# A change to a kernel

A Trainium2 kernel in raw Bass. Each change is traced through the code before it is run; then its result is given, and at the end why.

## The inputs

The reference program's inputs, by name, type and shape:

~~~text
x: float32 [2, 256, 512]
ctx_4096: float32 [2, 512, 512]
mask_1x1xSxS2_ff0: float32 [1, 1, 256, 512]
g_xattn: float32 [2]
g_ffn: float32 [2]
L0_xattn_Wq: float32 [4096, 512]
L0_xattn_Wk: float32 [1024, 512]
L0_xattn_Wv: float32 [1024, 512]
L0_xattn_Wo: float32 [512, 4096]
L0_xattn_q_norm_w: float32 [128]
L0_xattn_k_norm_w: float32 [128]
L0_ffn_W0: bfloat16 [1792, 512]
L0_ffn_bias0: bfloat16 [1792]
L0_ffn_W1: bfloat16 [512, 1792]
L0_ffn_bias1: bfloat16 [512]
L1_xattn_Wq: float32 [1536, 512]
L1_xattn_Wk: float32 [384, 512]
L1_xattn_Wv: float32 [384, 512]
L1_xattn_Wo: float32 [512, 1536]
L1_ffn_c1_w: float32 [16, 512]
L1_ffn_c2_w: float32 [1792, 16]
L1_ffn_w1: float32 [1792, 512]
L1_ffn_w2t: float32 [1792, 512]
~~~

## The kernel

This version passes the check below. Parts that the changes do not touch are left out, as marked.

~~~python
from contextlib import ExitStack
import concourse.bass as bass
from concourse import mybir
ALU = mybir.AluOpType
ACT = mybir.ActivationFunctionType
AX = mybir.AxisListType
F32 = mybir.dt.float32
F32R = mybir.dt.float32r
BF16 = mybir.dt.bfloat16
I32 = mybir.dt.int32
P = 128
BATCH, SEQ, DM, CTX = 2, 256, 512, 512
TOK = BATCH * SEQ
TT = TOK // P
KT = DM // P
CT = CTX // P
EPS = 1e-5
GRP = 4
KVH0, HD0 = 8, 128
KVH1, HD1 = 4, 96
KEYS1 = CTX + SEQ
KT1 = KEYS1 // P
SCALE0, SCALE1 = HD0 ** -0.5, HD1 ** -0.5
TILES = BATCH * GRP * (SEQ // P)
UNITS = TILES // 4
PIECES, FIRST, RAW_SLOTS, RAW = 10, 6, 2, 512
FF, RANK, SPARSE = 1792, 16, 32
FT = FF // P
NB = 4
FB = FF // NB
# ... lines 31 to 35 left out
def made(n, credit=0):
    return n + 1 + credit
def reuse(n):
    return n + 1
def place(j):
    return j // 8, j // 4 % 2 * 2 + j // 2 % 2, j % 2
def build(nc, x_in, ctxT, mask, gates, w0, q_norm, k_norm, ffn_w0, ffn_w1, ffn_b0, ffn_b1,
          w1_qkv, w1_o, c1T, c2T, w1_w2, out):
    with ExitStack() as ctx:
        def sb(name, shape, dt):
            return ctx.enter_context(nc.sbuf_tensor(name, shape, dt))
        def sem(name):
            return ctx.enter_context(nc.semaphore(name))
        pairs = sb("pairs", [P, 41472], F32R)
        plain = sb("plain", [P, 11136], F32)
        ident = sb("ident", [P, P], F32)
        small = sb("small", [P, 256], F32)
        psum = ctx.enter_context(nc.psum_tensor("psum", [P, 8, 512], F32))
        def pair(at, n, parts=P):
            return pairs[0:parts, at:at + n], pairs[0:parts, at + n:at + 2 * n]
        def cut(pr, pattern, **kw):
            return tuple(v.rearrange(pattern, **kw) for v in pr)
        def of(pr, *index):
            return tuple(v[index] for v in pr)
        ALL = slice(None)
        SCR = 3072 + RAW_SLOTS * RAW
        x_sb = plain[:, 0:2048].rearrange("p (t d) -> p t d", t=TT)
        nmask = plain[:, 2048:3072].rearrange("p (t k) -> p t k", t=SEQ // P)
        raw = plain[:, 3072:SCR].rearrange("p (s n) -> p s n", s=RAW_SLOTS)
        xn = plain[:, SCR:SCR + 2048].rearrange("p (t d) -> p t d", t=TT)
# ... lines 66 to 73 left out
        xnT_p = cut(pair(8192, 2048), "p (k n) -> p k n", k=KT)
# ... lines 75 to 78 left out
        q0_p = cut(pair(22528, 2048), "p (h n) -> p h n", h=GRP)
        k0_p = cut(pair(26624, 1024), "p (b n) -> p b n", b=BATCH)
        v0_p = cut(pair(28672, 1024), "p (t n) -> p t n", t=2 * CT)
        pt0_p = cut(pair(30720, 2048), "p (k n) -> p k n", k=CT)
        ot0_p = [cut(pair(34816 + 2048 * b, 1024), "p (h n) -> p h n", h=GRP) for b in range(BATCH)]
        wkv1_f, wq1_f, wo1_f = pair(12288, 768), pair(13824, 1536), pair(16896, 2048, HD1)
        wkv1_p = cut(wkv1_f, "p (k n) -> p k n", k=KT)
        wq1_p = cut(wq1_f, "p (k n) -> p k n", k=KT)
        wo1_p = cut(wo1_f, "p (h n) -> p h n", h=GRP)
        q1_p = cut(pair(20992, 2048, HD1), "p (h n) -> p h n", h=GRP)
        k1_p = cut(pair(25088, 1536, HD1), "p (b n) -> p b n", b=BATCH)
        v1_p = cut(pair(28160, 1152), "p (t n) -> p t n", t=2 * KT1)
        pt1_p = cut(pair(30464, 3072), "p (k n) -> p k n", k=KT1)
        ot1_p = [cut(pair(36608 + 2048 * b, 1024, HD1), "p (h n) -> p h n", h=GRP) for b in range(BATCH)]
        up_p = cut(pair(8192, 7168), "p (k n) -> p k n", k=KT)
# ... lines 94 to 102 stand in the diff
        w_a, w_b = plain[:, 7680:8704], plain[:, 8704:9728]
        w_raw16 = plain[:, 9728:10240].bitcast(BF16)
        w_slot = [w_a, w_b]
        bias0 = plain[:, 9728:10624].bitcast(BF16)
# ... lines 107 to 115 stand in the diff
        at = [0]
# ... lines 117 to 121 left out
        var_eps, rstd, minus_half = cols(8), cols(8), cols(8)
# ... lines 123 to 130 left out
        block_max = cols(BLOCKS := FF // SPARSE)
        x_loaded, mask_loaded, bias_loaded, stored = (sem(n) for n in ("x_loaded", "mask_loaded", "bias_loaded", "stored"))
        cols_loaded, rank_loaded = sem("cols_loaded"), sem("rank_loaded")
        w16_loaded, w_stored, store_turn = sem("w16_loaded"), sem("w_stored"), sem("store_turn")
        ctx_loaded = [sem(f"ctx_loaded{s}") for s in range(2)]
        ctx_hi, ctx_ready = sem("ctx_hi"), sem("ctx_ready")
# ... lines 137 to 145 left out
        FEED = NORM + "w_hi w_done h_ps h_done tr_ps tr_hi tr_done y_ps "
        A = [sems("a0_", ATTN + PROJ0), sems("a1_", ATTN)]
# ... lines 148 to 154 stand in the diff
            pe.matmul(o, a[0], b[1], start=False, stop=False)
            return pe.matmul(o, a[1], b[0], start=False, stop=last)
        def lo_part(dve, pr, src):
            return dve.tensor_tensor(pr[1], src, pr[0].bitcast(F32), ALU.subtract)
# ... lines 159 to 169 left out
        def number(i, k, last=False):
            return i * PIECES + k if last else i * PIECES + FIRST + k
        def load_piece(sp, layer, head, k, n):
            s = k % RAW_SLOTS
            _, width, parts = piece(layer, k)
            sp.wait_ge(A[layer]["raw_done"], reuse(n))
            if layer == 0:
                src = w0[bass.ts(head, P), RAW * k:RAW * k + RAW]
            elif k < FIRST:
# ... lines 179 to 185 stand in the diff
            def head(i):
# ... lines 187 to 193 left out
                        store_group(sp, i, 0)
# ... lines 195 to 206 stand in the diff
        def store_group(sp, j, s):
            sp.wait_ge(F[0]["quant"], (2 * j + s) * QUANT + QUANT)
            sp.sem_inc(store_turn, 1)
            sp.dma_start(w_scratch[s][bass.ts(j, P), :], w_a).then_inc(w_stored, 16)
# ... lines 211 to 221 stand in the diff
        def dve_norm(dve, S):
            for t in range(TT):
                dve.bn_stats(stats[:, t, :], x_sb[:, t, :]).then_inc(S["stats"], 1)
            for t in range(TT):
                dve.wait_ge(S["stats"], made(t))
                dve.bn_aggr(meanvar[:, t, :], stats[:, t, :]).then_inc(S["var"], 1)
            dve.wait_ge(S["var"], TT)
            dve.tensor_scalar(var_eps[:, 0:TT], meanvar[:, :, 1], EPS, None, ALU.add).then_inc(S["var_eps"], 1)
            dve.wait_ge(S["rstd"], 1)
            for t in range(TT):
                dve.tensor_scalar(xn[:, t, :], x_sb[:, t, :], meanvar[:, t, 0:1], rstd[:, t:t + 1],
                                  ALU.subtract, ALU.mult).then_inc(S["xn"], 1)
        def pool_inv_root(pool, ready, value, done, src, dst):
            pool.wait_ge(ready, value)
            pool.tensor_tensor(dst, src, minus_half[:, 0:src.shape[1]], ALU.pow).then_inc(done, 1)
        def pe_norm_T(pe, S):
            pe.wait_ge(S["xn"], TT)
            for k in range(KT):
                pe.wait_ge(S["xt_done"], reuse(k))
                for t in range(TT):
                    last = pe.transpose(psum[:, 4 + k % 2, t * P:t * P + P], xn[:, t, k * P:k * P + P], ident[:, :])
                last.then_inc(S["xt_ps"], 1)
        def act_norm_T(act, S):
            for k in range(KT):
                act.wait_ge(S["xt_ps"], made(k))
                act.activation(xnT_p[0][:, k, :], psum[:, 4 + k % 2, :], ACT.Copy).then_inc(S["xt_hi"], 1)
        def dve_norm_T(dve, S):
            dve.sem_inc(S["xt_done"], 2)
            for k in range(KT):
                dve.wait_ge(S["xt_hi"], made(k))
                lo_part(dve, of(xnT_p, ALL, k), psum[:, 4 + k % 2, :]).then_inc(S["xt_done"], 1)
        HALF = TILES // 2
# ... lines 254 to 256 left out
        PROJ = [[("q", 0, 0), ("q", 1, 1), ("qT", 0, 1), ("qT", 1, 2), ("kv", 0, 3), ("kv", 1, 4), ("kT", 0, 6)],
# ... lines 258 to 260 left out
        def projections(layer, i, s, more):
            if s >= HALF and not more:
                return []
            return proj_of(layer, half_of(i, s), (s // HALF + 1) % 2, [x for x in enumerate(PROJ[layer]) if x[1][2] == s % HALF])
        def proj_of(layer, H, b, chosen):
            m = len(PROJ[layer])
            return [(H * m + r, 4 + (b * m + r) % 2 if layer == 0 else 7, what, x, b) for r, (what, x, _) in chosen]
        def all_projections(layer):
            return proj_of(layer, 0, 0, list(enumerate(PROJ[layer])))
        def pieces(layer, s, more):
            return [k for k in SPLIT[layer].get(s, []) if more or k >= FIRST]
        QUANT, READ = 9, 4
        GROUPS = FT
# ... lines 274 to 321 left out
        down_f = pair(22528, 7168)
# ... lines 323 to 350 left out
        def unit_of(i, s):
# ... lines 352 to 361 stand in the diff
            for k in range(KT):
                if k >= 2:
                    sp.wait_ge(ctx_ready, made(k - 2))
                sp.dma_start(ctx_raw[:, k % 2, :], ctxT[k * P:k * P + P, :]).then_inc(ctx_loaded[k % 2], 16)
            load_weights(sp, 0, KVH0)
            sp.wait_ge(w_stored, GROUPS * 16)
            sp.dma_start(bias0, ffn_b0.rearrange("(a n) -> a n", a=1).broadcast_to([P, FF])).then_inc(bias_loaded, 16)
            sp.dma_start(bias1, ffn_b1.rearrange("(a n) -> a n", a=1).broadcast_to([P, DM])).then_inc(bias_loaded, 16)
            for s in range(2):
                sp.dma_start(w_slot[s], w_scratch[s][0:P, :]).then_inc(w_loaded[0][s], 16)
            with sp.Fori(1, GROUPS // 2) as j:
# ... lines 373 to 387 stand in the diff
        @block.gpsimd
        def _(pool):
            pool.memset(ident[:, :], 0.0).then_inc(ident_zero, 1)
# ... lines 391 to 399 left out
            def inverse_root(H, what, x):
                n = H * 3 + ROOTS[what, x]
                src, dst = (q_sum, q_inv) if what == "q" else (k_sum, k_inv)
# ... lines 403 to 421 left out
            with pool.Fori(1, KVH0 - 1) as i:
                head(0, i, True)
# ... lines 424 to 431 stand in the diff
            with pool.Fori(0, TT) as i:
                pool_inv_root(pool, F[1]["var_eps"], made(i), F[1]["rstd"], var_eps[:, 0:1], rstd[:, 0:1])
        @block.tensor
        def _(pe):
            pe.wait_ge(ident_ready, 1)
            pe.sem_inc(A[0]["pv_ps"], 1)
# ... lines 438 to 489 left out
            def project(layer, n, bank, what, x, b, H, weights):
# ... lines 491 to 523 left out
                else:
                    for e in range(3):
                        c = 3 * x + e
                        src, r = (ctx_p, b * CTX + c * P) if c < CT else (xnT_p, b * SEQ + (c - CT) * P)
# ... lines 528 to 531 left out
            def attention(layer, i, prev=True, more=True, current=True):
                for s in range(TILES if current else HALF):
                    n = i * TILES + s
                    if current:
                        if s % HALF == 0:
                            m = len(PROJ[layer])
                            pe.wait_ge(A[layer]["pj_done"], made((2 * i + s // HALF) * m + (6, 3)[layer], 2 - layer))
                        scores(layer, n, s)
                    if (current and s >= 2) or (prev and s < 2):
                        transposed_probs(layer, n - 2, s)
                    if s % 4 == 2 and ((current and s > 2) or (prev and s == 2)):
# ... lines 543 to 545 left out
                    if current:
# ... lines 547 to 562 stand in the diff
                pe.wait_ge(w_loaded[0][s], turn * 16 + 16)
                for e in range(2):
                    pe.wait_ge(S["w_done"], reuse(2 * g + e))
# ... lines 566 to 573 left out
            def transpose_row(S, src, t, ready, value):
                pe.wait_ge(ready, value)
                pe.wait_ge(S["xt_done"], reuse(t))
                for c in range(KT):
                    last = pe.transpose(psum[:, 7, c * P:c * P + P], src[:, c * P:c * P + P], ident[:, :])
                last.then_inc(S["xt_ps"], 1)
            def hidden(S, t):
                pe.wait_ge(S["xt_done"], made(t, 1))
                if S is F[0] and t == 0:
                    pe.wait_ge(S["w_done"], made(GROUPS - 1, 2))
                for n in range(NB):
                    if S is F[0]:
                        pe.wait_ge(S["h_done"], reuse(t * NB + n))
# ... lines 587 to 593 stand in the diff
                        g = AFTER_BLOCK[t, n]
                        transpose_group(g, g % 2, g // 2)
            def transpose_hidden(S, t, ready, value, each=0):
                for q in range(4):
                    pe.wait_ge(ready, value + each * min(NB - 1, (4 * q + 4) * P // FB))
                    pe.wait_ge(S["tr_done"], reuse(t * 4 + q))
                    for c in range(4 * q, min(4 * q + 4, FT)):
                        last = pe.transpose(psum[:, 4 + q % 2, (c % 4) * P:(c % 4 + 1) * P], hid_a[:, c * P:c * P + P], ident[:, :])
# ... lines 602 to 607 stand in the diff
                        last = product(pe, psum[:, 6, :], of(hT_p, ALL, c), of(down_p, ALL, c), c == 0, c == FT - 1)
# ... lines 609 to 614 stand in the diff
            for t in range(TT):
                if t + 1 < TT:
                    hidden(S, t + 1)
                if t == 0:
                    for g in LATE_GROUPS:
                        transpose_group(g, g % 2, g // 2)
                    pe.wait_ge(S["w_done"], made(2 * GROUPS - 1, 2))
                transpose_hidden(S, t, S["quant"], quantised(quant_h(t)))
# ... lines 623 to 632 stand in the diff
                pe.wait_ge(S["xt_done"], made(t, 1))
                for k in range(KT):
                    last = product(pe, psum[:, 7, 0:P], of(c1_p, ALL, k), of(xt_p, ALL, k), k == 0, k == KT - 1)
                last.then_inc(S["u_ps"], 1)
                pe.wait_ge(S["u_done"], made(t))
                for n in range(NB):
                    pe.wait_ge(S["h_done"], reuse(t * NB + n))
# ... lines 640 to 653 left out
        def _(act):
# ... lines 655 to 691 left out
            def project_hi(layer, n, bank, what, x, b, H):
                S = A[layer]
                act.wait_ge(S["pj_ps"], made(n))
                if layer == 0 and (what, x) in SUMS:
                    act.wait_ge(S["sums"], reuse(H * 4 + SUMS[what, x]))
                    if what == "q":
                        act.activation(squares, psum[:, bank, :], ACT.Square).then_inc(S["pj_act"], 1)
                    else:
                        act.activation(squares[:, 0:2 * HD0].rearrange("p (t n) -> p t n", t=2),
                                       psum[:, bank, :].rearrange("p (t n) -> p t n", t=2)[:, :, 0:HD0], ACT.Square)
                        act.activation(*projected0(what, x, b, 0, bank), ACT.Copy).then_inc(S["pj_act"], 1)
                elif layer == 0:
                    act.activation(*projected0(what, x, b, 0, bank), ACT.Copy,
                                   scale=qk_w[:, 0:1] if what == "kT" else 1.0).then_inc(S["pj_act"], 1)
                else:
                    act.activation(*projected1(what, x, b, 0), ACT.Copy,
                                   scale=SCALE1 if what == "q" else 1.0).then_inc(S["pj_act"], 1)
            def attention(layer, i, prev=True, more=True, current=True):
                for s in range(TILES if current else HALF):
# ... lines 711 to 717 left out
                    if current:
                        for pj, bank, what, x, b in projections(layer, i, s, more):
                            project_hi(layer, pj, bank, what, x, b, half_of(i, s))
                        for k in pieces(layer, s, more):
# ... lines 722 to 739 stand in the diff
                for e in range(2):
                    act.wait_ge(S["w_ps"], made(2 * g + e))
                    dst = group_dst(0, g, e)
                    act.activation(dst, psum[:, 4 + e, :] if len(dst.shape) == 2 else
                                   psum[:, 4 + e, :].rearrange("p (k n) -> p k n", k=KT), ACT.Copy).then_inc(S["w_hi"], 1)
# ... lines 745 to 749 left out
            def hidden_hi(S, t):
                for q in range(4):
                    c0, c1 = 4 * q, min(4 * q + 4, FT)
                    act.wait_ge(S["tr_ps"], made(t * 4 + q))
                    act.activation(hT_p[0][:, c0:c1, :], psum[:, 4 + q % 2, 0:(c1 - c0) * P].rearrange("p (f n) -> p f n", n=P),
                                   ACT.Copy).then_inc(S["tr_hi"], 1)
            def gelu(t):
                for n in range(NB):
                    act.wait_ge(S["h_done"], made(t * NB + n, NB))
# ... lines 759 to 764 stand in the diff
            for g in (10, 11) + LATE_GROUPS:
                group_hi(g)
            for t in range(TT):
                hidden_hi(S, t)
                if t + 2 < TT:
# ... lines 770 to 791 stand in the diff
                hidden_hi(S, t)
# ... lines 793 to 795 left out
        def _(dve):
            for n in range(2):
                dve.sem_inc(A[n]["t_done"], 2)
                dve.sem_inc(A[n]["pj_done"], 2 - n)
# ... lines 800 to 808 stand in the diff
            dve.wait_ge(x_loaded, 16)
            dve_norm(dve, A[0])
            for k in range(KT):
                dve.wait_ge(ctx_hi, made(k))
                lo_part(dve, of(ctx_p, ALL, k), ctx_raw[:, k % 2, :]).then_inc(ctx_ready, 1)
# ... lines 814 to 864 left out
            def project_lo(layer, n, bank, what, x, b, H):
                S = A[layer]
                dve.wait_ge(S["pj_act"], made(n))
                if layer == 1:
                    (lo, src), (hi, _) = projected1(what, x, b, 1), projected1(what, x, b, 0)
                    if what == "q":
                        dve.scalar_tensor_tensor(out=lo, in0=src, scalar=SCALE1, in1=hi.bitcast(F32),
                                                 op0=ALU.mult, op1=ALU.subtract).then_inc(S["pj_done"], 1)
                    else:
                        lo_part(dve, (hi, lo), src).then_inc(S["pj_done"], 1)
                    return
                if what == "q":
                    dve.tensor_reduce(q_sum, squares.rearrange("p (h n) -> p h n", h=GRP), AX.X, ALU.add).then_inc(S["sums"], 1)
                    with_mean(H, what, x, q_sum)
                    return
                (lo, src), (hi, _) = projected0(what, x, b, 1, bank), projected0(what, x, b, 0, bank)
                if what == "kT":
                    dve.scalar_tensor_tensor(out=lo, in0=src, scalar=qk_w[:, 0:1], in1=hi.bitcast(F32),
                                             op0=ALU.mult, op1=ALU.subtract).then_inc(S["pj_done"], 1)
                    return
                if what == "kv":
                    dve.tensor_copy(kn[:, 2 * x:2 * x + 2, :], psum[:, bank, :].rearrange("p (t n) -> p t n", t=2)[:, :, 0:HD0])
                lo_part(dve, (hi, lo), src).then_inc(S["pj_done"], 1)
                if what == "kv":
                    dve.tensor_reduce(k_sum[:, 2 * x:2 * x + 2], squares[:, 0:2 * HD0].rearrange("p (t n) -> p t n", t=2),
                                      AX.X, ALU.add).then_inc(S["sums"], 1)
                    if x == 1:
                        with_mean(H, what, x, k_sum)
# ... lines 893 to 913 left out
            def attention(layer, i, prev=True, more=True, current=True):
                for s in range(TILES if current else HALF):
# ... lines 916 to 928 left out
                    if current:
                        for pj in projections(layer, i, s, more):
                            if pj[2:4] != ("qT", 0):
# ... lines 932 to 940 stand in the diff
                    normalise_q(0, 0, q0[0], q0[1])
# ... lines 942 to 946 left out
                    todo = [kT]
# ... lines 948 to 952 left out
                attention(layer, heads - 1, more=False)
# ... lines 954 to 959 stand in the diff
                step = [0]
# ... lines 961 to 987 left out
            def group_lo(g):
                for e in range(2):
                    dve.wait_ge(S["w_hi"], made(2 * g + e))
                    hi, lo = group_dst(0, g, e), group_dst(1, g, e)
                    src = psum[:, 4 + e, :] if len(lo.shape) == 2 else psum[:, 4 + e, :].rearrange("p (k n) -> p k n", k=KT)
# ... lines 993 to 996 left out
            def norm_row(S, t, dst):
                dve.bn_stats(stats[:, 0, :], x_sb[:, t, :]).then_inc(S["stats"], 1)
                dve.wait_ge(S["stats"], made(t))
                dve.bn_aggr(meanvar[:, 0, :], stats[:, 0, :]).then_inc(S["var"], 1)
                dve.wait_ge(S["var"], made(t))
# ... lines 1002 to 1007 stand in the diff
# ... lines 1008 to 1032 left out
            for t in range(TT):
# ... lines 1034 to 1045 left out
                dve.wait_ge(S["y_ps"], made(t))
                dve.tensor_tensor(y16, psum[:, 6, :], bias1, ALU.add).then_inc(S["y16"], 1)
# ... lines 1048 to 1069 stand in the diff
                dve.wait_ge(S["u_hi"], made(t))
                lo_part(dve, u_p, psum[0:RANK, 7, 0:P]).then_inc(S["u_done"], 1)
                nb = FB // SPARSE
                for n in range(NB):
                    c = slice(n * FB, n * FB + FB)
                    dve.wait_ge(S["g_ps"], made(t * NB + n))
# ... lines 1076 to 1104 stand in the diff
                    row_lo(S, t + 1)
                if t + 2 < TT:
                    norm_row(S, t + 2, hid_b[:, 0:DM])
                hidden_lo(S, t)
                if t + 1 < TT:
                    choose(t + 1)
                dve.wait_ge(S["y_ps"], made(t))
                dve.scalar_tensor_tensor(out=x_sb[:, t, :], in0=psum[:, 6, :], scalar=tanh_gate[:, 3:4], in1=x_sb[:, t, :],
                                         op0=ALU.mult, op1=ALU.add).then_inc(S["x_done"], 1)
                if t + 1 < TT:
                    relu(t + 1)
def kernel(**inputs):
# ... lines 1117 to 1130 left out
    k1, v1 = heads(a["L1_xattn_Wk"], KVH1, HD1), heads(a["L1_xattn_Wv"], KVH1, HD1)
# ... lines 1132 to 1143 stand in the diff
        "w0": w0, "q_norm": a["L0_xattn_q_norm_w"], "k_norm": a["L0_xattn_k_norm_w"],
# ... lines 1145 to 1154 left out
~~~

## The check

Each version is built for the chip and then run in the instruction-level simulator with its race detector on. The run must end, and the outputs must be finite and agree with the reference within bounds. A version can fail by a data race, a semaphore race, a deadlock, NaN or inf, wrong values, a read of memory that it has not written, or a refusal by the build. The simulator fills memory that was never written with NaN and refuses most reads of bytes that still belong to an earlier tile.

## Change 1, to the kernel above

~~~diff
--- before.py
+++ after.py
@@ -94,9 +94,11 @@
         down_p = cut(pair(22528, 7168), "p (f n) -> p f n", f=FT)
         xt_p = cut(pair(36864, 512), "p (k n) -> p k n", k=KT)
         hT_p = cut(pair(37888, 1792), "p (f n) -> p f n", f=FT)
-        c1_p = cut(pair(0, 512), "p (k n) -> p k n", k=KT)
-        c2_p = pair(1024, 1792, RANK)
-        u_p = pair(4608, P, RANK)
+        up1_p = cut(pair(0, 7168), "p (k n) -> p k n", k=KT)
+        c1_p = cut(pair(14336, 512), "p (k n) -> p k n", k=KT)
+        c1_all = pairs[:, 14336:15360]
+        u_p = pair(15360, P, RANK)
+        c2_p = pair(16896, 1792, RANK)
         hid_a, hid_b = plain[:, 2048:2048 + FF], plain[:, 2048 + FF:2048 + 2 * FF]
         row_a, row_b = plain[:, 5632:6144], plain[:, 6144:6656]
         hid16 = plain[:, 6656:7552].bitcast(BF16)
@@ -107,9 +109,11 @@
         bias1 = plain[:, 10624:10880].bitcast(BF16)
         xh16 = plain[:, 10880:11136].bitcast(BF16)
         y16 = xh16
-        w_raw = plain[:, 2048:4096].rearrange("p (s n) -> p s n", s=2)
-        rank_raw = plain[0:RANK, 6144:6144 + FF]
-        c1_raw = plain[:, 8000:8064].rearrange("p (k n) -> p k n", k=KT)
+        raw1 = plain[:, 8704:9728].rearrange("p (s n) -> p s n", s=RAW_SLOTS)
+        w1_slot = [plain[:, at:at + 1024] for at in (5632, 6656, 7680, 3072)]
+        mask16 = plain[:, 9728:10624].bitcast(BF16)
+        c1_raw = plain[:, 10624:10688].rearrange("p (k n) -> p k n", k=KT)
+        c2_raw = [(slice(0, 1024), plain[0:RANK, 2048:3072]), (slice(1024, FF), plain[0:RANK, 9728:9728 + FF - 1024])]
         key_tile = sb("key_tile", [P, 48], F32)
         key_int = key_tile[:, 0:SPARSE].bitcast(I32)
         first_key = key_tile[:, SPARSE:SPARSE + SPARSE // 2].bitcast(BF16)
@@ -148,7 +152,7 @@
         F = [sems("f0_", FEED + "w_ps quant act y16"),
              sems("f1_", FEED + "rank_hi rank_ready u_ps u_hi u_done g_ps max eq cand keymax mask")]
         raw_loaded = [[sem(f"a{n}_raw_loaded{s}") for s in range(RAW_SLOTS)] for n in range(2)]
-        w_loaded = [[sem(f"f{n}_w_loaded{s}") for s in range(2)] for n in range(2)]
+        w_loaded = [[sem(f"f{n}_w_loaded{s}") for s in range(2 + 2 * n)] for n in range(2)]
         block = ctx.enter_context(nc.Block())
         def product(pe, o, a, b, first=True, last=True):
             pe.matmul(o, a[0], b[0], start=first, stop=False)
@@ -179,7 +183,7 @@
                 src = w1_qkv[bass.ts(head, P), width * k:width * k + width]
             else:
                 src = w1_o[bass.ts(head, HD1), RAW * (k - 6):RAW * (k - 5)]
-            sp.dma_start(raw[0:parts, s, 0:width], src).then_inc(raw_loaded[layer][s], 16)
+            sp.dma_start((raw, raw1)[layer][0:parts, s, 0:width], src).then_inc(raw_loaded[layer][s], 16)
         def load_weights(sp, layer, heads):
             for k in range(FIRST):
                 load_piece(sp, layer, 0, k, k)
@@ -195,12 +199,23 @@
             if layer == 0:
                 load_group(sp, 0, 0)
             head(0)
+            if layer == 1:
+                sp.wait_ge(A[1]["xt_done"], made(TT - 1, 1))
+                sp.dma_start(c1_raw, c1T.rearrange("(k p) n -> p k n", p=P)).then_inc(rank_loaded, 16)
+                for where, tile in c2_raw:
+                    sp.dma_start(tile, c2T[:, where]).then_inc(rank_loaded, 16)
+                for g in range(SLOTS1):
+                    load_group1(sp, g)
             with sp.Fori(1, heads - 1) as i:
                 head(i)
             if layer == 0:
                 store_group(sp, GROUPS // 2 - 1, 1)
             for k in range(FIRST, PIECES):
                 load_piece(sp, layer, heads - 1, k, number(heads - 1, k, True))
+        def load_group1(sp, g):
+            if g >= SLOTS1:
+                sp.wait_ge(F[1]["w_done"], made(g - SLOTS1))
+            sp.dma_start(w1_slot[g % SLOTS1], w1_w2[g * P:g * P + P, :]).then_inc(w_loaded[1][g % SLOTS1], 16)
         def load_group(sp, j, s):
             wait(sp, F[0]["quant"], (2 * j + s - 1) * QUANT + READ)
             sp.dma_start(w_raw16, ffn_w[s][bass.ts(j, P), :]).then_inc(w16_loaded, 16)
@@ -211,11 +226,11 @@
         def piece_hi(act, layer, k, n, half):
             dst, width, parts = piece(layer, k)
             act.wait_ge(raw_loaded[layer][k % RAW_SLOTS], half * 16 + 16)
-            act.activation(dst[0], raw[0:parts, k % RAW_SLOTS, 0:width], ACT.Copy).then_inc(A[layer]["w_hi"], 1)
+            act.activation(dst[0], (raw, raw1)[layer][0:parts, k % RAW_SLOTS, 0:width], ACT.Copy).then_inc(A[layer]["w_hi"], 1)
         def piece_lo(pool, layer, k, n):
             dst, width, parts = piece(layer, k)
             pool.wait_ge(A[layer]["w_hi"], made(n))
-            pool.tensor_tensor(dst[1], raw[0:parts, k % RAW_SLOTS, 0:width], dst[0].bitcast(F32),
+            pool.tensor_tensor(dst[1], (raw, raw1)[layer][0:parts, k % RAW_SLOTS, 0:width], dst[0].bitcast(F32),
                                ALU.subtract).then_inc(A[layer]["raw_done"], 1)
         def half_number(i, k, last=False):
             return i * (PIECES // 2) + (k + (0 if last else FIRST)) // 2
@@ -352,10 +367,14 @@
             return i * UNITS + (s - 6) // 4
         def sequence_of(s):
             return (s - 6) // 4 % UNITS // 2
-        def weight_group(part, i, s):
-            if s == 0:
-                return up_p[part][:, :, bass.ts(i, 2 * P)], w_raw[:, s, :].rearrange("p (k n) -> p k n", k=KT)
-            return down_f[part][:, bass.ts(i, 2 * DM)], w_raw[:, s, :]
+        SLOTS1 = 4
+        def group1(part, g):
+            src = w1_slot[g % SLOTS1]
+            if g < GROUPS // 2:
+                return up1_p[part][:, :, g * 2 * P:(g + 1) * 2 * P], src.rearrange("p (k n) -> p k n", k=KT)
+            return down_f[part][:, (g - GROUPS // 2) * 2 * DM:(g - GROUPS // 2 + 1) * 2 * DM], src
+        def group1_of_step(s):
+            return s - HALF if 0 <= s - HALF < GROUPS // 2 else None
         @block.sync
         def _(sp):
             sp.dma_start(x_sb, x_in.rearrange("(t p) d -> p t d", p=P)).then_inc(x_loaded, 16)
@@ -373,15 +392,10 @@
                 for s in range(2):
                     sp.wait_ge(F[0]["w_ps"], made(2 * (2 * j + s) - 3))
                     sp.dma_start(w_slot[s], w_scratch[s][bass.ts(j, P), :]).then_inc(w_loaded[0][s], 16)
-            sp.wait_ge(F[0]["x_done"], made(TT - 1, 1))
+            sp.wait_ge(F[0]["w_ps"], made(2 * GROUPS - 1))
             load_weights(sp, 1, KVH1)
-            sp.wait_ge(A[1]["x_done"], made(TT * KVH1 - 1, 1))
-            sp.dma_start(c1_raw, c1T.rearrange("(k p) n -> p k n", p=P)).then_inc(rank_loaded, 16)
-            sp.dma_start(rank_raw, c2T).then_inc(rank_loaded, 16)
-            with sp.Fori(0, FT // 2) as i:
-                for s in range(2):
-                    sp.wait_ge(F[1]["w_done"], reuse(i * 2 + s))
-                    sp.dma_start(w_raw[:, s, :], w1_w2[bass.ds(i * 2 * P + s * P, P), :]).then_inc(w_loaded[1][s], 16)
+            for g in range(SLOTS1, GROUPS):
+                load_group1(sp, g)
             sp.wait_ge(F[1]["x_done"], made(TT - 1, 1))
             sp.dma_start(out.rearrange("(t p) d -> p t d", p=P), x_sb).then_inc(stored, 16)
             sp.wait_ge(stored, 16)
@@ -424,8 +438,11 @@
             head(0, KVH0 - 1, False)
             with pool.Fori(0, TT) as i:
                 pool_inv_root(pool, F[0]["var_eps"], made(i), F[0]["rstd"], var_eps[:, 0:1], rstd[:, 0:1])
-            pool_inv_root(pool, A[1]["var_eps"], 1, A[1]["rstd"], var_eps[:, 0:TT], rstd[:, 0:TT])
+            for t in range(BATCH):
+                pool_inv_root(pool, A[1]["var_eps"], made(t), A[1]["rstd"], var_eps[:, 0:1], rstd[:, 0:1])
             first_pieces(1)
+            for t in range(BATCH, TT):
+                pool_inv_root(pool, A[1]["var_eps"], made(t), A[1]["rstd"], var_eps[:, 0:1], rstd[:, 0:1])
             with pool.Fori(0, KVH1 - 1) as i:
                 head(1, i, True)
             head(1, KVH1 - 1, False)
@@ -547,16 +564,16 @@
                         for pj, bank, what, x, b in projections(layer, i, s, more):
                             project(layer, pj, bank, what, x, b, half_of(i, s), number(i, 0) if s >= HALF else None)
             def attention_layer(layer, heads):
-                pe_norm_T(pe, A[layer])
-                pe.wait_ge(ctx_ready, KT)
-                pe.wait_ge(A[layer]["xt_done"], made(KT - 1, 2))
-                for pj, bank, what, x, b in all_projections(layer):
-                    project(layer, pj, bank, what, x, b, 0, 0)
                 attention(layer, 0, prev=False)
                 with pe.Fori(1, heads - 1) as i:
                     attention(layer, i)
                 attention(layer, heads - 1, more=False)
                 attention(layer, heads, current=False)
+            pe_norm_T(pe, A[0])
+            pe.wait_ge(ctx_ready, KT)
+            pe.wait_ge(A[0]["xt_done"], made(KT - 1, 2))
+            for pj, bank, what, x, b in all_projections(0):
+                project(0, pj, bank, what, x, b, 0, 0)
             attention_layer(0, KVH0)
             S = F[0]
             def transpose_group(g, s, turn):
@@ -587,7 +604,7 @@
                     else:
                         pe.wait_ge(S["eq"], made(t * NB + n))
                     for k in range(KT):
-                        last = product(pe, psum[:, n, 0:FB], of(xt_p, ALL, k), of(up_p, ALL, k, slice(n * FB, n * FB + FB)),
+                        last = product(pe, psum[:, n, 0:FB], of(xt_p, ALL, k), of(up_p if S is F[0] else up1_p, ALL, k, slice(n * FB, n * FB + FB)),
                                        k == 0, k == KT - 1)
                     last.then_inc(S["h_ps"], 1)
                     if S is F[0] and (t, n) in AFTER_BLOCK:
@@ -602,6 +619,8 @@
                     last.then_inc(S["tr_ps"], 1)
             def down(S, t):
                 pe.wait_ge(S["x_done"], reuse(t))
+                if S is F[1] and t == 0:
+                    pe.wait_ge(S["w_done"], made(GROUPS - 1))
                 for q in range(4):
                     pe.wait_ge(S["tr_done"], made(t * 4 + q, 2))
                     for c in range(4 * q, min(4 * q + 4, FT)):
@@ -609,6 +628,14 @@
                 last.then_inc(S["y_ps"], 1)
             def row0(t):
                 transpose_row(S, row_a, t, S["quant"], quantised(quant_x(t)))
+            def transpose_normalised(t):
+                pe.wait_ge(A[1]["xn"], made(t))
+                pe.wait_ge(A[1]["xt_done"], reuse(t))
+                if t == TT // 2:
+                    pe.wait_ge(A[1]["pj_done"], made(len(PROJ[1]) - 1, 1))
+                for k in range(KT):
+                    last = pe.transpose(psum[:, 7, k * P:k * P + P], xn[:, t, k * P:k * P + P], ident[:, :])
+                last.then_inc(A[1]["xt_ps"], 1)
             row0(0)
             hidden(S, 0)
             row0(1)
@@ -623,10 +650,19 @@
                 if t + 2 < TT:
                     row0(t + 2)
                 down(S, t)
+                if t == 2:
+                    for row in range(TT // 2):
+                        transpose_normalised(row)
+                    pe.wait_ge(A[1]["xt_done"], made(TT // 2 - 1, 1))
+                    for pj, bank, what, x, b in all_projections(1):
+                        project(1, pj, bank, what, x, b, 0, 0)
+            for row in range(TT // 2, TT):
+                transpose_normalised(row)
+            pe.wait_ge(A[1]["xt_done"], made(TT - 1, 1))
             attention_layer(1, KVH1)
             S = F[1]
-            pe.wait_ge(S["rank_ready"], 2)
-            pe.wait_ge(S["w_done"], made(FT - 1, 2))
+            pe.wait_ge(S["w_done"], made(GROUPS // 2 - 1))
+            pe.wait_ge(S["rank_ready"], 3)
             def row1(t):
                 transpose_row(S, hid_b, t, S["xn"], made(t))
             def low_rank(t):
@@ -722,18 +758,29 @@
                             if k == FIRST:
                                 wait(act, A[layer]["y_ps"], made(i * TT - 1))
                             piece_hi(act, layer, k, number(i, k, not more), half_number(i, k, not more))
+                        if layer == 1 and not more and group1_of_step(s) is not None:
+                            group1_hi(group1_of_step(s))
+                        if layer == 1 and not more and s == TILES - 1:
+                            act.wait_ge(F[1]["rank_hi"], 1)
+                            act.wait_ge(rank_loaded, 48)
+                            act.activation(c1_p[0][:, :, 0:RANK], c1_raw, ACT.Copy).then_inc(F[1]["rank_hi"], 1)
+            def group1_hi(g):
+                act.wait_ge(w_loaded[1][g % SLOTS1], g // SLOTS1 * 16 + 16)
+                act.activation(*group1(0, g), ACT.Copy).then_inc(F[1]["w_hi"], 1)
             def attention_layer(layer, heads):
-                act_norm_T(act, A[layer])
-                for k in range(FIRST):
-                    piece_hi(act, layer, k, k, k // 2)
-                for pj, bank, what, x, b in all_projections(layer):
-                    project_hi(layer, pj, bank, what, x, b, 0)
                 attention(layer, 0, prev=False)
                 with act.Fori(1, heads - 1) as i:
                     attention(layer, i)
                 attention(layer, heads - 1, more=False)
                 attention(layer, heads, current=False)
+            def first_half(layer):
+                for k in range(FIRST):
+                    piece_hi(act, layer, k, k, k // 2)
+                for pj, bank, what, x, b in all_projections(layer):
+                    project_hi(layer, pj, bank, what, x, b, 0)
+            act_norm_T(act, A[0])
             act.wait_ge(qk_ready, 1)
+            first_half(0)
             attention_layer(0, KVH0)
             S = F[0]
             def group_hi(g):
@@ -759,6 +806,10 @@
                     act.activation(hid16[:, n * FB:n * FB + FB], hid_b[:, n * FB:n * FB + FB], ACT.Gelu).then_inc(S["act"], 1)
                     if (t, n) in AFTER_BLOCK and t == 0:
                         group_hi(AFTER_BLOCK[t, n])
+            def normalised_hi(t):
+                act.wait_ge(A[1]["xt_ps"], made(t))
+                act.activation(xnT_p[0][:, :, t * P:t * P + P], psum[:, 7, :].rearrange("p (k n) -> p k n", k=KT), ACT.Copy)\
+                   .then_inc(A[1]["xt_hi"], 1)
             row_hi(S, 0)
             gelu(0)
             row_hi(S, 1)
@@ -770,22 +821,28 @@
                     row_hi(S, t + 2)
                 if t + 1 < TT:
                     gelu(t + 1)
+                if t == 2:
+                    for row in range(TT // 2):
+                        normalised_hi(row)
+                    first_half(1)
+            for row in range(TT // 2, TT):
+                normalised_hi(row)
             attention_layer(1, KVH1)
             S = F[1]
-            act.wait_ge(S["rank_hi"], 1)
-            act.wait_ge(rank_loaded, 32)
-            act.activation(c1_p[0][:, :, 0:RANK], c1_raw, ACT.Copy).then_inc(S["rank_hi"], 1)
-            act.activation(c2_p[0], rank_raw, ACT.Copy).then_inc(S["rank_hi"], 1)
-            with act.Fori(0, FT // 2) as i:
-                for s in range(2):
-                    act.wait_ge(w_loaded[1][s], i * 16 + 16)
-                    dst, src = weight_group(0, i, s)
-                    act.activation(dst, src, ACT.Copy).then_inc(S["w_hi"], 1)
+            act.wait_ge(A[1]["y_ps"], made(TT * KVH1 - 1))
+            for where, tile in c2_raw:
+                act.activation(c2_p[0][:, where], tile, ACT.Copy).then_inc(S["rank_hi"], 1)
             def low_rank_hi(t):
                 act.wait_ge(S["u_ps"], made(t))
                 act.activation(u_p[0], psum[0:RANK, 7, 0:P], ACT.Copy).then_inc(S["u_hi"], 1)
+            for g in (7, 8):
+                group1_hi(g)
             row_hi(S, 0)
+            for g in (9, 10):
+                group1_hi(g)
             low_rank_hi(0)
+            for g in (11, 12, 13):
+                group1_hi(g)
             for t in range(TT):
                 if t + 1 < TT:
                     row_hi(S, t + 1)
@@ -800,9 +857,12 @@
                 dve.sem_inc(A[n]["o_done"], 1)
                 dve.sem_inc(A[n]["x_done"], 1)
                 dve.sem_inc(F[n]["xt_done"], 1)
+                if n == 0:
+                    dve.sem_inc(F[0]["w_done"], 2)
+                else:
+                    dve.sem_inc(A[1]["xt_done"], 1)
                 dve.sem_inc(F[n]["tr_done"], 2)
                 dve.sem_inc(F[n]["x_done"], 1)
-                dve.sem_inc(F[n]["w_done"], 2)
                 dve.sem_inc(F[n]["h_done"], NB)
             dve.sem_inc(A[0]["sums"], 1)
             dve.sem_inc(A[0]["shift"], 2)
@@ -932,9 +992,19 @@
                                 project_lo(layer, *pj, half_of(i, s))
                         if layer == 0 and more:
                             quantise_group(dve, "dve", i, s)
+                        if layer == 1 and not more and group1_of_step(s) is not None:
+                            group1_lo(group1_of_step(s))
+                        if layer == 1 and not more and s == HALF:
+                            dve.memset(c1_all.bitcast(F32), 0.0).then_inc(F[1]["rank_hi"], 1)
+                        if layer == 1 and not more and s == TILES - 1:
+                            dve.wait_ge(F[1]["rank_hi"], 2)
+                            lo_part(dve, of(c1_p, ALL, ALL, slice(0, RANK)), c1_raw).then_inc(F[1]["rank_ready"], 1)
+            def group1_lo(g):
+                dve.wait_ge(F[1]["w_hi"], made(g))
+                (lo, src), (hi, _) = group1(1, g), group1(0, g)
+                lo_part(dve, (hi, lo), src).then_inc(F[1]["w_done"], 1)
             def attention_layer(layer, heads):
-                dve_norm_T(dve, A[layer])
-                todo = all_projections(layer)
+                todo = all_projections(layer) if layer == 0 else []
                 if layer == 0:
                     q0, q1, qT0, qT1, kv0, kv1, kT = todo
                     project_lo(0, *q0, 0)
@@ -954,6 +1024,7 @@
                 attention(layer, heads, current=False)
             dve.wait_ge(nmask_ready, 1)
             dve.wait_ge(tanh_ready, 1)
+            dve_norm_T(dve, A[0])
             attention_layer(0, KVH0)
             S = F[0]
             def quantise(src, a, b, chunks, n):
@@ -1002,6 +1073,13 @@
                 dve.tensor_scalar(var_eps[:, 0:1], meanvar[:, 0, 1:2], EPS, None, ALU.add).then_inc(S["var_eps"], 1)
                 dve.wait_ge(S["rstd"], made(t))
                 dve.tensor_scalar(dst, x_sb[:, t, :], meanvar[:, 0, 0:1], rstd[:, 0:1], ALU.subtract, ALU.mult).then_inc(S["xn"], 1)
+            def normalised(t):
+                dve.wait_ge(F[0]["x_done"], made(t, 1))
+                norm_row(A[1], t, xn[:, t, :])
+            def normalised_lo(t):
+                dve.wait_ge(A[1]["xt_hi"], made(t))
+                lo_part(dve, of(xnT_p, ALL, ALL, slice(t * P, t * P + P)), psum[:, 7, :].rearrange("p (k n) -> p k n", k=KT))\
+                    .then_inc(A[1]["xt_done"], 1)
             def row_lo(S, t):
                 dve.wait_ge(S["xt_hi"], made(t))
                 lo_part(dve, xt_p, psum[:, 7, :].rearrange("p (k n) -> p k n", k=KT)).then_inc(S["xt_done"], 1)
@@ -1048,22 +1126,26 @@
                 dve.wait_ge(S["y16"], made(t))
                 dve.scalar_tensor_tensor(out=x_sb[:, t, :], in0=y16, scalar=tanh_gate[:, 2:3], in1=x_sb[:, t, :],
                                          op0=ALU.mult, op1=ALU.add).then_inc(S["x_done"], 1)
-            dve.wait_ge(F[0]["x_done"], made(TT - 1, 1))
-            dve_norm(dve, A[1])
+                if t == 2:
+                    for row in range(TT // 2):
+                        normalised(row)
+                    for row in range(TT // 2):
+                        normalised_lo(row)
+                    for pj in all_projections(1):
+                        project_lo(1, *pj, 0)
+            for row in range(TT // 2, TT):
+                normalised(row)
+            for row in range(TT // 2, TT):
+                normalised_lo(row)
             attention_layer(1, KVH1)
             S = F[1]
             dve.wait_ge(A[1]["x_done"], made(TT * KVH1 - 1, 1))
-            dve.memset(pairs[:, 0:1024].bitcast(F32), 0.0).then_inc(S["rank_hi"], 1)
             dve.wait_ge(key_ready, 1)
             dve.tensor_copy(first_key, key_int).then_inc(S["keymax"], 1)
-            dve.wait_ge(S["rank_hi"], 3)
-            lo_part(dve, of(c1_p, ALL, ALL, slice(0, RANK)), c1_raw).then_inc(S["rank_ready"], 1)
-            lo_part(dve, c2_p, rank_raw).then_inc(S["rank_ready"], 1)
-            with dve.Fori(0, FT // 2) as i:
-                for s in range(2):
-                    dve.wait_ge(S["w_hi"], made(i * 2 + s))
-                    (lo, src), (hi, _) = weight_group(1, i, s), weight_group(0, i, s)
-                    lo_part(dve, (hi, lo), src).then_inc(S["w_done"], 1)
+            def second_low_rank():
+                for n, (where, tile) in enumerate(c2_raw):
+                    dve.wait_ge(S["rank_hi"], 3 + n)
+                    lo_part(dve, of(c2_p, ALL, where), tile).then_inc(S["rank_ready"], 1)
             def by_block(v):
                 return v.rearrange("p (b n) -> p b n", n=SPARSE)
             def choose(t):
@@ -1076,29 +1158,36 @@
                     dve.tensor_reduce(block_max[:, n * nb:n * nb + nb], by_block(psum[:, n, 0:FB]), AX.X, ALU.max)\
                        .then_inc(S["max"], 1)
                     dve.wait_ge(S["max"], made(t * NB + n))
-                    dve.tensor_tensor(by_block(hid16[:, c]), by_block(psum[:, n, 0:FB]),
+                    dve.tensor_tensor(by_block(mask16[:, c]), by_block(psum[:, n, 0:FB]),
                                       block_max[:, n * nb:n * nb + nb].unsqueeze(2).broadcast_to([P, nb, SPARSE]),
                                       ALU.is_equal).then_inc(S["eq"], 1)
                 dve.wait_ge(S["eq"], made(t * NB + NB - 1))
                 dve.wait_ge(S["keymax"], made(t))
-                dve.tensor_tensor(by_block(hid16), by_block(hid16),
+                dve.tensor_tensor(by_block(mask16), by_block(mask16),
                                   first_key.unsqueeze(1).broadcast_to([P, BLOCKS, SPARSE]), ALU.mult).then_inc(S["cand"], 1)
                 dve.wait_ge(S["cand"], made(t))
-                dve.tensor_reduce(block_max, by_block(hid16), AX.X, ALU.max).then_inc(S["keymax"], 1)
+                dve.tensor_reduce(block_max, by_block(mask16), AX.X, ALU.max).then_inc(S["keymax"], 1)
                 dve.wait_ge(S["keymax"], made(t, 1))
-                dve.tensor_tensor(by_block(hid16), by_block(hid16), block_max.unsqueeze(2).broadcast_to([P, BLOCKS, SPARSE]),
+                dve.tensor_tensor(by_block(mask16), by_block(mask16), block_max.unsqueeze(2).broadcast_to([P, BLOCKS, SPARSE]),
                                   ALU.is_equal).then_inc(S["mask"], 1)
             def relu(t):
                 dve.wait_ge(S["mask"], made(t))
                 for n in range(NB):
                     c = slice(n * FB, n * FB + FB)
                     dve.wait_ge(S["h_ps"], made(t * NB + n))
-                    dve.scalar_tensor_tensor(out=hid_a[:, c], in0=psum[:, n, 0:FB], scalar=0.0, in1=hid16[:, c],
+                    dve.scalar_tensor_tensor(out=hid_a[:, c], in0=psum[:, n, 0:FB], scalar=0.0, in1=mask16[:, c],
                                              op0=ALU.max, op1=ALU.mult).then_inc(S["h_done"], 1)
             norm_row(S, 0, hid_b[:, 0:DM])
+            second_low_rank()
+            for g in (7, 8):
+                group1_lo(g)
             row_lo(S, 0)
             norm_row(S, 1, hid_b[:, 0:DM])
+            for g in (9, 10):
+                group1_lo(g)
             choose(0)
+            for g in (11, 12, 13):
+                group1_lo(g)
             relu(0)
             for t in range(TT):
                 if t + 1 < TT:
@@ -1132,12 +1221,10 @@
     q1 = heads(a["L1_xattn_Wq"], KVH1, GRP * HD1)
     w1_qkv = np.concatenate([q1.reshape(KVH1, P, -1), np.concatenate([k1, v1], 3).reshape(KVH1, P, -1)], 2).reshape(KVH1 * P, -1)
     w1_o = outs(a["L1_xattn_Wo"], KVH1 * GRP, HD1).reshape(KVH1 * HD1, -1)
-    def groups(first, second):
-        return np.stack([first.reshape(FT // 2, P, -1), second.reshape(FT // 2, P, -1)], 1).reshape(FT * P, -1)
     ffn_w = np.concatenate([a["L0_ffn_W0"].reshape(FT // 2, 2, P, DM).transpose(0, 2, 1, 3).reshape(-1, P, 1024),
                             a["L0_ffn_W1"].reshape(DM // P, P, FT // 2, 2, P).transpose(2, 1, 3, 0, 4).reshape(-1, P, 1024)])
-    w1_w2 = groups(a["L1_ffn_w1"].reshape(FT // 2, 2 * P, KT, P).transpose(0, 3, 2, 1),
-                   a["L1_ffn_w2t"].reshape(FT // 2, 2, P, DM).transpose(0, 2, 1, 3))
+    w1_w2 = np.concatenate([a["L1_ffn_w1"].reshape(FT // 2, 2 * P, KT, P).transpose(0, 3, 2, 1).reshape(-1, 1024),
+                            a["L1_ffn_w2t"].reshape(FT // 2, 2, P, DM).transpose(0, 2, 1, 3).reshape(-1, 1024)])
     tensors = {
         "x_in": a["x"].reshape(TOK, DM), "ctxT": a["ctx_4096"].reshape(BATCH * CTX, DM).T,
         "mask": a["mask_1x1xSxS2_ff0"].reshape(SEQ, CTX), "gates": np.concatenate([a["g_xattn"], a["g_ffn"]]),
~~~

### Trace

1. The diff, in order.
 - Layout: `up1_p` at pairs 0:14336, `c1_p` 14336:15360, `u_p` 15360:15616, `c2_p` 16896:20480.
 - Raw tiles in plain: `raw1` 8704:9728, `w1_slot` at 5632, 6656, 7680 and 3072 (1024 each), `mask16` 9728:10624, `c1_raw` 10624:10688, `c2_raw` 2048:3072 and 9728:10496.
 - `w_loaded[1]` gets four semaphores. Layer-1 pieces use `raw1`.
 - Sync loads c1, c2 and four weight groups after `head(0)` of layer 1. `load_weights(sp, 1, ...)` now waits on `F[0]["w_ps"]` instead of `F[0]["x_done"]`.
 - `group1` replaces `weight_group`; groups 0..6 run in the last attention head, 7..13 in FFN 1.
 - Pool takes roots per row for layer 1, two of them before `first_pieces(1)`.
 - PE, ACT and DVE normalise and transpose rows 0 and 1 and run `all_projections(1)` inside FFN 0 when `t == 2`; rows 2 and 3 follow the loop. Bank 7 serves all of this.
 - Initial increments for `F[1]["w_done"]` go and `A[1]["xt_done"]` gets one. The mask moves to `mask16`. The host packs weights with `concatenate`.

2. Weight slots. Group 4 waits `w_done >= made(0) = 1`, group 13 waits `made(9) = 10`. With no initial credit, `group1_lo(g)` makes the count g+1, so slot g % 4 has been read by DVE, and by ACT before it through `w_hi`. ACT waits `g // 4 * 16 + 16`: 16 for group 0, 64 for group 13. The slot has its own semaphore and one load in flight, so the full 16 is sound. This closes.

3. Does the early load into `raw1` hit `w_b`, the same 8704:9728? Sync waits `made(2 * GROUPS - 1) = 28` on `w_ps`, the last transpose of group 13, and PE is the reader of the two slots. The raw pieces also wait on `raw_done`. Closed by `sp.wait_ge(F[0]["w_ps"], made(2 * GROUPS - 1))`.

4. `A[1]["xt_done"]`. It starts at 1. `transpose_normalised(0)` waits 1 and passes. Row 1 waits 2, given by `normalised_lo(0)`. The projections wait `made(1, 1) = 3`, the value after two rows. Row 2 waits 3, row 3 waits 4, the attention waits `made(3, 1) = 5`. Row 2 also waits on `pj_done` for the last projection, so bank 7 is free. Counts agree.

5. Can the new middle section deadlock? Pool serves four FFN 0 roots, then A[1] rows 0 and 1, then `first_pieces(1)`. DVE writes `x_done` for row 2 before `normalised(0)`. ACT does `normalised_hi` for rows 0 and 1, then `first_half(1)`, whose pieces feed Pool. PE transposes, then projects. The order is the same on all engines, and rows 2 and 3 come after `first_pieces`. No cycle in the printed lines.

6. xn rows 0 and 1 are plain 4096:5120, inside `hid_b` 3840:5632. `gelu(3)` reads `hid_b`. Whether DVE has waited for that GELU before `normalised(0)` lies in the left-out lines 1034 to 1045. No finding rests on it.

7. What do the early layer-1 writes into pairs land on? `xnT_p` is 8192:12288 and the layer-1 weights 12288:20992, all inside `up_p` 8192:22528. PE issues `hidden(S, t + 1)` at the head of t = 2, which is the last use of `up_p` in FFN 0. The ACT writes follow `xt_ps` of `transpose_normalised(0)`, and the Trainium skill's TensorE page says matmuls complete in program order. So `up_p` is dead by then, and this part closes.

8. The projection results are next. `q1_p = pair(20992, 2048, HD1)`: hi 20992:23040, lo 23040:25088. `k1_p = pair(25088, 1536, HD1)`: 25088:28160. `v1_p = pair(28160, 1152)`: 28160:30464. The FFN 0 down weights are `down_p = pair(22528, 7168)`: hi 22528:29696, lo 29696:36864. So head 3 of q hi, all of q lo, all of k and v hi fall in the hi half of `down_p`; v lo 29312:30464 crosses into the lo half.

9. Is `down_p` still needed? In the PE loop the body ends `down(S, t)`, then `if t == 2:` the projections. TT is 4, so t = 3 still runs `transpose_hidden(S, 3, ...)` and `down(S, 3)`, which reads `of(down_p, ALL, c)` for c = 0..13 with no switch on S. Before the change layer-1 projections started after `F[0]["x_done"]` for row 3. That removed order was what protected `down_p`.

10. Could the writes come after `down(3)`? ACT calls `first_half(1)` at t = 2, before `hidden_hi(S, 3)`. DVE calls `project_lo(1, *pj, 0)` at t = 2. `down(3)` waits `tr_done >= made(12, 2) = 15`, which needs `tr_hi` of t = 3, issued by ACT after `first_half(1)`. PE itself waits through the projection chain too. So the overwrite always comes first. For k of batch 0, hi 25088:25856 covers the last part of block c = 5 of `down_p` (25088:25600) and half of block 6, in 96 partitions.

11. Correction to step 10: with 512 columns per block, 22528 + 5 * 512 = 25088, so k hi covers all of block 5 and half of block 6. The finding is unchanged.

12. Is it a race rather than wrong values? The `down(2)` reads precede the projection matmuls on PE, and the writes wait on `pj_ps`. ACT writes raise `pj_act`, on which DVE waits. DVE finishes its t = 2 list before the t = 3 `tr_done` that PE waits on. Accesses are thus chained by semaphores; only the last DVE write relies on DVE order ahead of its later increment. The bytes are valid finite f32r data, so neither NaN nor unwritten memory follows.

13. Remaining places. `rank_loaded` waits 48 for three DMAs, `rank_ready` 3 for one plus two. These agree.

14. Weighing: the overwrite of `down_p` before `down(3)` is certain on every schedule. Row tile 3 of FFN 0 would be multiplied by queries, keys and values in place of many weights, then added to x and carried into the output. A race report on the same bytes, or on `hid_b`, is the lesser possibility. The forecast is finite but wrong values.

Verdict before the run: it gives wrong values (chance of passing: 6 in 100).

### Result

The version failed with a data race.

~~~text
RaceCondition: Single-core race (core 0)
WRITE(plain) without proper synchronization with prior op READ(plain) which is Activation instruction #582, but this WRITE is only synchronized with Activation instructions through #581.
Prior Instruction I-6724 : ACT Activation wait:S[f0_h_done]>=17 out=[dt.bfloat16@plain_set+13312:[[22272, 128], [1, 448]]] in=[dt.float32@plain_set+3840:[[11136, 128], [1, 448]], 0, 1, 0] func=ActivationFunctionType.Gelu  update:S[f0_act]++1
Current Instruction I-8834 : DVE TensorScalarPtr wait:S[a1_rstd]>=1 out=[dt.float32@plain_set+4096:[[11136, 128], [1, 512]]] in=[dt.float32@plain_set:[[11136, 128], [1, 512]], dt.float32@small_set+24:[[256, 128], [1, 1]], dt.float32@small_set+40:[[256, 128], [1, 1]]] op0=AluOpType.subtract reverse0=False op1=AluOpType.mult reverse1=False apply_transpose=False is_tensor_scalar_addr=False is_scalar_tensor_tensor=False is_tensor_tensor_scan=False negate_second_output=False  update:S[a1_xn]++1
~~~

## Trying a fix

ACT instruction #582, I-6724, is the GELU of t = 3, n = 0 (`made(12, 4)` = 17), reading plain 3840:4288. DVE I-8834 is `normalised(0)` writing xn row 0 at 4096:4608; its order reaches only #581. `if t == 2:` put that write beside live `hid_b`. The same condition lets layer-1 projections overwrite `down_p` before `down(3)`, as steps 8 to 10 found. A wait on `act` alone would leave that fault, so the three `t == 2` blocks belong in the last turn, after `down(3)`. The same slip stands in FFN 1: `w1_slot[3]`, 3072:4096, holds group 7 while `norm_row(S, 0, ...)` writes `hid_b` 3840:4352, ahead of `group1_lo(7)`. Rows at 4352:4864 clear every slot.

~~~diff
--- before.py
+++ after.py
@@ -651,5 +651,5 @@
                     row0(t + 2)
                 down(S, t)
-                if t == 2:
+                if t == TT - 1:
                     for row in range(TT // 2):
                         transpose_normalised(row)
@@ -665,5 +665,5 @@
             pe.wait_ge(S["rank_ready"], 3)
             def row1(t):
-                transpose_row(S, hid_b, t, S["xn"], made(t))
+                transpose_row(S, hid_b[:, DM:2 * DM], t, S["xn"], made(t))
             def low_rank(t):
                 pe.wait_ge(S["xt_done"], made(t, 1))
@@ -822,5 +822,5 @@
                 if t + 1 < TT:
                     gelu(t + 1)
-                if t == 2:
+                if t == TT - 1:
                     for row in range(TT // 2):
                         normalised_hi(row)
@@ -1127,5 +1127,5 @@
                 dve.scalar_tensor_tensor(out=x_sb[:, t, :], in0=y16, scalar=tanh_gate[:, 2:3], in1=x_sb[:, t, :],
                                          op0=ALU.mult, op1=ALU.add).then_inc(S["x_done"], 1)
-                if t == 2:
+                if t == TT - 1:
                     for row in range(TT // 2):
                         normalised(row)
@@ -1178,10 +1178,10 @@
                     dve.scalar_tensor_tensor(out=hid_a[:, c], in0=psum[:, n, 0:FB], scalar=0.0, in1=mask16[:, c],
                                              op0=ALU.max, op1=ALU.mult).then_inc(S["h_done"], 1)
-            norm_row(S, 0, hid_b[:, 0:DM])
+            norm_row(S, 0, hid_b[:, DM:2 * DM])
             second_low_rank()
             for g in (7, 8):
                 group1_lo(g)
             row_lo(S, 0)
-            norm_row(S, 1, hid_b[:, 0:DM])
+            norm_row(S, 1, hid_b[:, DM:2 * DM])
             for g in (9, 10):
                 group1_lo(g)
@@ -1194,5 +1194,5 @@
                     row_lo(S, t + 1)
                 if t + 2 < TT:
-                    norm_row(S, t + 2, hid_b[:, 0:DM])
+                    norm_row(S, t + 2, hid_b[:, DM:2 * DM])
                 hidden_lo(S, t)
                 if t + 1 < TT:
~~~

In turn 3 DVE follows `y_ps` of row 3, so the GELU reads and `down(3)` are over before xn, queries, keys or values are written. Counts and the order of engines stay as they were. The moved FFN 1 row shares nothing with the four slots. What remains open is the left-out attention scratch and the piece schedule, which may collide with the early loads or hold up Sync. A pass is somewhat likelier than not. Chance of passing: 66 in 100.

The patched version failed with a data race.

~~~text
RaceCondition: Single-core race (core 0)
WRITE(plain) without proper synchronization with prior op READ(plain) which is DVE instruction #1815, but this WRITE is only synchronized with DVE instructions through #1814.
Prior Instruction I-9758 : DVE TensorTensor wait:S[f1_w_hi]>=12 out=[dt.float32r@pairs_set+33792:[[41472, 128], [1, 1024]]] in=[dt.float32@plain_set+3072:[[11136, 128], [1, 1024]], dt.float32@pairs_set+26624:[[41472, 128], [1, 1024]]] op=AluOpType.subtract  update:S[f1_w_done]++1
[cut]
~~~

### A second try, on top of the first

The first fault is gone: the run now reaches FFN 1, and this one, which it hid, shows. I-9758 waits `f1_w_hi` >= 12, so it is `group1_lo(11)`, DVE #1815, reading `w1_slot[3]` at plain 3072:4096. The line of the writer is cut. It is likely `relu(0)`: its `hid_a` is 2048:3840, and block n = 2 ends at 3392. Its wait on `mask` covers the last instruction of `choose(0)`, which precedes `group1_lo(11)` and fits #1814; its `h_ps` waits lead through PE back to the `eq` increments of `choose(0)` at most. The change put the raw groups between the two, and program order on DVE is no completion. `relu(0)` therefore needs `w_done` at `made(GROUPS - 1)` = 14, which counts groups 11, 12 and 13. Earlier raw reads precede later DVE waits.

~~~diff
--- before.py
+++ after.py
@@ -1189,4 +1189,5 @@
             for g in (11, 12, 13):
                 group1_lo(g)
+            dve.wait_ge(S["w_done"], made(GROUPS - 1))
             relu(0)
             for t in range(TT):
~~~

With no initial credit, 14 increments of `w_done` come from groups 0 to 13, all issued by DVE before the new wait, so it adds no cycle and makes every slot's read complete before `hid_a` is written. Values do not change. The writer's line was cut, so its name is an inference, and the rest of FFN 1, with its left-out lines, has still to be run. A pass is likely. Chance of passing: 82 in 100.

The patched version passed the check.

The run agrees with the inferred writer, since the `w_done` wait removed the report, but that wait also stands before every later DVE write and the writer's line was never printed. It was not run on a chip. The patch cures these faults but gives up the overlap of batch 0's preparation with turn 3 of FFN 0. "`relu(0)` therefore needs `w_done` at `made(GROUPS - 1)` = 14" is false: `made(11)` = 12 covers slot 3's last reader; groups 12 and 13 share nothing with `hid_a`. No run tested the moved rows alone.

## Why change 1 failed

The rule, from the Trainium skill's architecture page: engines run in parallel, and unsynchronised access to the same memory is a real hazard. DVE's `y_ps` wait at t = 2 reaches back only to work before `gelu(3)`, and `normalised(0)` then waits on DVE and Pool results alone. The old `dve_norm(dve, A[1])` came after row 3's `x_done`, hence after that GELU. If DVE came first on a chip, GELU would read normalised values (not run).

The second fault's rule comes from the check's report, read with the inferred writer: a DVE write over bytes that an earlier DVE instruction reads needs a wait or an explicit drain that covers that read. Issue order alone does not satisfy the check. Nothing printed shows that a chip would meet this second fault, for DVE issues the read before the write. Before the change all the weight groups preceded `norm_row(S, 0, ...)`, whose waits on later DVE increments covered their reads before `relu(0)`.

The trace in hindsight. Step 6 had the right pair, xn rows at 4096:5120 against `gelu(3)` on `hid_b`, and fairly left it open because the DVE lines before it are left out.

Step 2 is the real miss. It closed `w1_slot` on semaphore counts and never compared addresses. Slot 3 aliases both the normalised row and `hid_a`. The row's overlap with group 7 stood in print, and no printed wait orders that write after ACT's `group1_hi(7)`. It was mended before any run could report it. The second run reported group 11's read of slot 3, and `relu(0)` is the writer inferred for it.

Steps 8 to 12 hold on recount, apart from the wording of step 10 that step 11 corrects: the overwrite of `down_p` before `down(S, 3)` is a further fault, which the stopped run never showed. The patched version lacks it, since its layer-1 projections follow `down(S, 3)` in the last turn.

Step 14 ranked wrong values above a race that step 6 had not closed.

To carry over. When work of the next layer is moved inside or ahead of other work, compare the column range of every tile that it writes or reads, raw slots and row buffers included, with the tiles that any engine still uses, the same engine too. For each overlap in which one side writes, unless both are PE matmuls or transposes of one row tile, name the wait, chain of waits or explicit drain that orders the two; correct slot counts do not protect aliased columns.
